# A change to a kernel

A Trainium2 kernel in raw Bass. Each change is traced through the code before it is run; then its result is given, and at the end why.

## The inputs

From the reference program:

~~~python
kernel_name = 'mk_seq_preln_d1_jaxref_r4_938cf9'
~~~

The reference program's inputs, by name, type and shape:

~~~text
L0_attn_hidden_states: float32 [8, 512, 512]
L0_attn_wq_a: float32 [384, 512]
L0_attn_q_norm_w: float32 [384]
L0_attn_wq_b: float32 [3072, 384]
L0_attn_wkv_a: float32 [192, 512]
L0_attn_kv_norm_w: float32 [128]
L0_attn_wkv_b: float32 [4096, 128]
L0_attn_wo: float32 [512, 2048]
L0_ffn_gate_w: float32 [512, 1536]
L0_ffn_up_w: float32 [512, 1536]
L0_ffn_down_w: float32 [1536, 512]
L0_ffn_gate_scale: float32 [1536]
L0_ffn_up_scale: float32 [1536]
L0_ffn_down_scale: float32 [512]
~~~

## The kernel

This version passes the check below. Parts that the changes do not touch are left out, as marked.

~~~python
from contextlib import ExitStack
import concourse.bass as bass
import numpy as np
from concourse import mybir
F32 = mybir.dt.float32
F16 = mybir.dt.float16
F8 = mybir.dt.float8e4
I32 = mybir.dt.int32
U16 = mybir.dt.uint16
ALU = mybir.AluOpType
ACT = mybir.ActivationFunctionType
AX_X = mybir.AxisListType.X
P = 128
B, S, H = 8, 512, 512
NH = 16
# ... lines 16 to 19 left out
NT = S // P
# ... lines 21 to 23 left out
HR = DR // 2
# ... lines 25 to 29 left out
KS = 2.0**6
SQ = 2.0**6
VS = 2.0**8
# ... lines 33 to 50 left out
def ffn_made(c):
# ... lines 52 to 57 stand in the diff
RSQRT_MAGIC = 0x5F3759DF
RSQRT_OPS = 9
RMS_N = RSQRT_OPS
def build(nc, x, w_a, w_pe, w_nope, w_k, w_v, w_o, norm_cols, kv_norm_row, w_ffn,
          gate_scale, up_scale, down_scale, ident_d, cos_d, sin_d, out):
    ctx = ExitStack()
    with ctx:
        def sb(name, shape, dt):
            return ctx.enter_context(nc.sbuf_tensor(name, shape, dt))
        def sem(name):
            return ctx.enter_context(nc.semaphore(name))
# ... lines 69 to 71 left out
        WVO = sb("WVO", [P, NH, 2, H], F16)
# ... lines 73 to 92 left out
        esum = sb("esum", [P, 2, NT], F32)
        dsum = sb("dsum", [P, NT], F32)
        rden = sb("rden", [P, NT], F32)
        rden_end = sb("rden_end", [P, NT], F32)
        ARENA_B = 109056
        arena = sb("arena", [P, ARENA_B // 4], F32)
        def carve(at, dt, *shape):
            size = {F32: 4, F16: 2, F8: 1, U16: 2}[dt]
            n = int(np.prod(shape))
            assert at % 4 == 0 and n * size % 4 == 0 and at + n * size <= ARENA_B, (at, shape)
            v = arena[:, at // 4:(at + n * size) // 4]
            if dt is not F32:
                v = v.bitcast(dt)
            if len(shape) == 1:
                return v
            names = "abcde"[:len(shape)]
            return v.rearrange(f"p ({' '.join(names)}) -> p {' '.join(names)}",
                               **{c: s for c, s in zip(names, shape)})
# ... lines 111 to 126 left out
        o_misc = take(6656)
# ... lines 128 to 132 left out
        KN, KPE = KRAW[:, :, 0:KL], KRAW[:, :, KL:KL + DR]
# ... lines 134 to 159 left out
        XR = carve(o_xr, F32, NT, H)
        XN = carve(o_xn, F32, NT, H)
        XT1 = carve(o_xn, F16, 2, NT, NK, P)
# ... lines 163 to 168 stand in the diff
        g_o = WVO.rearrange("p h a n -> p (h a n)").bitcast(F32).rearrange("p (h n) -> p h n", h=NH)
# ... lines 170 to 182 left out
        bank = [ctx.enter_context(nc.psum_tensor(f"bank{i}", [P, 512], F32)) for i in range(4, 8)]
        SC = ctx.enter_context(nc.psum_tensor("scores", [P, 4, 512], F32))
        BQ, BC, BO, BT = bank
        OBANK = (BO, BT, BC, BO)
        OBANK_END = (BO, BT, BC, BQ)
        VBANK_END = ((BQ[:, :], BC[:, :]), (SC[:, 0], SC[:, 1]))
        RBANK = (BO[:, :], BT[:, :])
        SETUP_KBANK = (BQ, BT, BC, BO)
# ... lines 191 to 196 stand in the diff
            "ld_id", "ld_const", "ld_ncol", "ld_a", "ld_pe", "ld_k", "ld_v", "ld_x", "ld_res", "ld_dsc",
            "stored", "turn", "c_cols", "k_scaled", "ab_psum", "vo_psum", "w_hi", "w_lo", "ab_cp", "ab_hi", "ab_lo",
# ... lines 199 to 202 left out
            "qpp", "rot4", "rot", "qpeh", "qpel",
# ... lines 204 to 214 stand in the diff
        class Chain:
            def __init__(self, eng, name, base):
                self.eng, self.sem, self.base, self.n = eng, s[name], base, 0
            def add(self, ins):
                self.n += 1
                ins.then_inc(self.sem, 1)
            def wait(self):
                self.eng.wait_ge(self.sem, self.base + self.n)
# ... lines 223 to 225 left out
        def tile(t):
            return slice(t * P, (t + 1) * P)
# ... lines 228 to 248 left out
        N_A, N_PE, N_AB, N_AB_FIRST = NK, NQ, NH // 4 * NQ, NQ
        N_W = N_A + N_PE + N_AB_FIRST
# ... lines 251 to 260 left out
        def _(sp):
# ... lines 262 to 286 left out
                sp.sem_inc(s["turn"])
# ... lines 288 to 291 left out
                sp.sem_inc(s["turn"])
# ... lines 293 to 297 left out
                sp.sem_inc(s["turn"])
# ... lines 299 to 324 left out
            def turn_input(b, p, stg):
                sp.wait_ge(s["xs"], (b + 1) * 2 * NT)
                for half in range(2):
                    two = slice(2 * half, 2 * half + 2)
                    sp.sem_inc(s["turn"])
                    sp.dma_start_transpose(XT1[:, p, two].rearrange("p t k q -> p (t k) q"),
                                           stg[:, p, two, :].rearrange("p t h -> p (t h)")).then_inc(s["xt1"], 16)
            def query_rows(a, half):
                two = slice(2 * half, 2 * half + 2)
                for p, made in enumerate(("qsh", "qsl")):
                    sp.wait_ge(s[made], a * NT + 2 * half + 2)
                    sp.sem_inc(s["turn"])
                    sp.dma_start_transpose(QT[:, p, two].rearrange("p t k q -> p (t k) q"),
                                           query_halves(a)[:, p, two, :].rearrange("p t n -> p (t n)")).then_inc(qt_t[half], 16)
            def key_rows(a):
                sp.wait_ge(s["kvh"], a + 1)
                sp.wait_ge(s["kvl"], a + 1)
                sp.sem_inc(s["turn"])
                sp.dma_start_transpose(KT.rearrange("p a (t q) -> p (a t) q", t=NT),
                                       KV.rearrange("p a t k -> p (a t k)")).then_inc(s["kt_t"], 16)
                sp.wait_ge(s["kph"], a * 2 + 2)
# ... lines 346 to 352 stand in the diff
                    if i == 6:
                        sp.wait_ge(s["qpel"], (b + 1) * N_ROT)
# ... lines 355 to 360 stand in the diff
                    if i == (2 if first else 1) and not last:
                        next_input(b)
                    if i in (11, 12) and not last:
# ... lines 364 to 369 stand in the diff
                    sp.wait_ge(s["qkv"], 2 * 2 * NT)
                    for c in range(NC_HEADS, NC_HEADS + 4):
                        weight_chunk(c)
                if not last:
# ... lines 374 to 383 left out
                    sp.wait_ge(s["qpel"], (b + 1) * N_ROT + NT)
# ... lines 385 to 392 left out
                if last:
                    sp.wait_ge(s["stored"], B * 16 * NT)
# ... lines 395 to 403 left out
            sp.dma_start(XR, x[0].rearrange("(t p) d -> p t d", p=P)).then_inc(s["ld_res"], 16)
# ... lines 405 to 408 left out
            rope_rows(1, 1)
# ... lines 410 to 417 stand in the diff
        def _(pe):
# ... lines 419 to 515 left out
            def absorb(h, g):
                if not (isinstance(g, int) and g == 0):
                    pe.wait_ge(s["qal"], g)
                if isinstance(h, int):
                    w = lambda p, j: WAB[:, p, h, tile(j)]
                else:
                    w = lambda p, j: WAB[:, p, :, :].rearrange("p h n -> p (h n)")[:, bass.ds(h * QL + j * P, P)]
                for j in range(NQ):
                    m = mul3(pe, BQ[:, :], lambda p: w(p, j), lambda p: QT[:, p, :, j, :], j == 0, j == NQ - 1)
                m.then_inc(s["qap"], 1)
            def scores(b, pair, par):
                g = b * NH + pair * 2 + par
                pe.wait_ge(s["qal"], g + 1)
                pe.wait_ge(q1_t[par], (b * (NH // 2) + pair + 1) * 16)
# ... lines 530 to 538 left out
                for t in range(NT):
                    dst = SC[:, t, :]
                    pe.matmul(dst, lhsT=Q1[:, par, tile(t)], rhs=KA[:, :], start=False, stop=False)
# ... lines 542 to 548 stand in the diff
                for j in range(NT):
                    pe.matmul(dst[:, :], lhsT=KV[:, 0, j, :], rhs=PT[:, par, 0, :, j, :], start=(j == 0), stop=False)
                    pe.matmul(dst[:, :], lhsT=KV[:, 1, j, :], rhs=PT[:, par, 0, :, j, :], start=False, stop=False)
                    m = pe.matmul(dst[:, :], lhsT=KV[:, 0, j, :], rhs=PT[:, par, 1, :, j, :], start=False,
                                  stop=(j == NT - 1))
                m.then_inc(s["ctp"], 1)
            def values_by_halves(b, par, dsts, ready=(), halves=range(2)):
                for half in halves:
                    pe.wait_ge(p_t[par][half], (b + 1) * (NH // 2) * 32)
                    if half < len(ready):
                        pe.wait_ge(*ready[half])
                    cols, two = slice(2 * half * P, 2 * half * P + 2 * P), slice(2 * half, 2 * half + 2)
                    for j in range(NT):
                        for m, (p, q) in enumerate(((0, 0), (1, 0), (0, 1))):
                            r = pe.matmul(dsts[half][:, cols], lhsT=KV[:, p, j, :], rhs=PT[:, par, q, two, j, :],
                                          start=(j == 0 and m == 0), stop=(j == NT - 1 and m == 2))
                    r.then_inc(s["ctp"], 1)
# ... lines 566 to 568 left out
            def end_project_out(b, k, half):
                h = NH - 2 + k
                for t in (2 * half, 2 * half + 1):
                    if t % 2 == 0:
                        n = b * N_CT + NH - 2 + 2 * k + t // 2 + 1
                        pe.wait_ge(s["cth"], n)
                        pe.wait_ge(s["ctl"], n)
                    pe.wait_ge(s["outr"], (b * NH + NH - 2) * NT + (t + 1 if k else 0))
                    mul3(pe, OBANK_END[t][:, :], lambda p: CT[:, p, tile(t)], lambda p: WVO[:, h, p, :], True,
                         True).then_inc(s["outp"], 1)
            def end_of_attention(b):
# ... lines 580 to 589 stand in the diff
                end_project_out(b, 0, 1)
# ... lines 591 to 593 left out
            def project_out(b, pair, par):
# ... lines 595 to 599 left out
                final = isinstance(h, int) and h == NH - 1
                n = b * N_CT + h + 1
                for t in range(NT):
                    if t == 0:
                        pe.wait_ge(s["cth"], n)
                        pe.wait_ge(s["ctl"], n)
# ... lines 606 to 614 stand in the diff
                if weights:
                    output_weights(pair * 2 + par)
                scores(b, pair, par)
                if not first:
                    values(b, *before(pair, par))
                if weights and (pair * 2 + par + 2) % 4 == 0:
                    pe.wait_ge(s["ab_lo"], (pair * 2 + par + 2) // 4 * NQ)
                if ahead:
                    absorb(pair * 2 + par + 2, b * NH + pair * 2 + par + 2)
                if not first:
                    project_out(b, *before(pair, par))
            def attention(b, last, first):
                base = b * NH
                if first:
                    pe.wait_ge(s["w_lo"], SETUP_N)
# ... lines 630 to 633 left out
                scores(b, 0, 0)
# ... lines 635 to 642 stand in the diff
                    with pe.Fori(1, NH // 2 - 1) as pair:
                        head_step(b, pair, 0)
# ... lines 645 to 648 left out
                final = NH // 2 - 1
# ... lines 650 to 654 left out
                values(b, final - 1, 1)
                lat = (b + 1) * (2 * NT)
# ... lines 657 to 668 stand in the diff
                pe.wait_ge(s["ph"], ph + 2)
# ... lines 670 to 678 left out
                pe.wait_ge(s["outr"], ph + 2)
# ... lines 680 to 776 left out
            def batch(b, last, first=False):
                attention(b, last, first)
                ffn(b, last, first)
# ... lines 780 to 790 left out
        def _(act):
# ... lines 792 to 829 left out
            def x_hi(u, tiles=range(NT)):
# ... lines 831 to 893 left out
            def qa_hi(g, par):
                act.wait_ge(s["qap"], g + 1)
                act.activation(QA[:, par, 0, :], BQ[:, :], ACT.Copy, scale=QDOWN).then_inc(s["qah"], 1)
            def probs(g, par, first):
                for t in range(NT):
                    act.wait_ge(s["shift"], NT * g + t + 1)
                    if not first and t % 2 == 0:
                        act.wait_ge(s["pl"], 2 * g - 1 + t // 2)
                    act.activation(P32[:, t, :], SC[:, t, :], ACT.Exp, scale=EXP_SCALE, bias=shift[:, t:t + 1],
                                   accum_out=esum[:, par, t:t + 1]).then_inc(s["ex"], 1)
                    act.activation(PH[:, par, t, :], SC[:, t, :], ACT.Exp, scale=EXP_SCALE,
                                   bias=shift[:, t:t + 1]).then_inc(s["ph"], 1)
            def head_step(i, base, par, chunk=None, weights=False):
                g = base + i
                if weights:
                    output_hi(i)
                probs(g, par, False)
                if chunk is not None:
# ... lines 912 to 921 stand in the diff
                if first:
                    rot_hi(b, N_ROT_FFN + 1)
                    probs(base + 1, 1, False)
                    rot_hi(b, N_ROT_FFN + 2)
                else:
# ... lines 927 to 948 stand in the diff
                        round_rest(chunk_of(i))
                    if not last:
                        latent(b + 1, k)
# ... lines 952 to 957 stand in the diff
                for i in range(2, 2 * NT - 2):
# ... lines 959 to 963 left out
            def ffn(b, last, first):
# ... lines 965 to 968 left out
                def fused_hi(c):
# ... lines 970 to 972 left out
                    act.activation(FU[:, c % 4, 0, :], FT[:, c % 2, :], ACT.Copy).then_inc(s["fh"], 1)
# ... lines 974 to 979 left out
                for c in range(NF):
# ... lines 981 to 995 left out
                    if chunk is not None:
                        round_rest(chunk)
# ... lines 998 to 1005 stand in the diff
                act.activation(WA[:, 0, k, :], g_a[:, k, :], ACT.Copy, scale=WS).then_inc(s["w_hi"], 1)
            x_hi(0)
# ... lines 1008 to 1023 left out
            act.wait_ge(s["c_cols"], 4)
# ... lines 1025 to 1032 stand in the diff
        def _(dve):
            def split_lo(dst, src, scale, hi):
                return dve.scalar_tensor_tensor(out=dst, in0=src, scalar=scale, in1=hi, op0=ALU.mult, op1=ALU.subtract)
            def weights_lo(n, src, dst, scale):
                dve.wait_ge(s["w_hi"], n + 1)
                split_lo(dst(1), src, scale, dst(0)).then_inc(s["w_lo"], 1)
# ... lines 1039 to 1100 left out
            def x_lo(u, tiles=range(NT)):
# ... lines 1102 to 1106 left out
            def next_norm(b, part):
# ... lines 1108 to 1148 left out
            def rot_products(a, n, src):
# ... lines 1150 to 1153 left out
                pair = src.rearrange("p (h d two) -> p h d two", d=HR, two=2)
# ... lines 1155 to 1159 left out
            def rot_lo(a, n):
                half, t = n // NT, n % NT
                heads = slice(half * 8, half * 8 + 8)
                dve.wait_ge(s["qpeh"], a * N_ROT + n + 1)
                hi, lo = (slice(DR * o, DR * o + DR) for o in (t % 2, 1 - t % 2))
                dve.tensor_tensor(QPE[:, heads, t, lo], rot_buf(a, n).rearrange("p (h d) -> p h d", h=NH // 2),
                                  QPE[:, heads, t, hi], ALU.subtract).then_inc(s["qpel"], 1)
# ... lines 1167 to 1198 left out
            def qa_lo(g, par):
                dve.wait_ge(s["qah"], g + 1)
                split_lo(QA[:, par, 1, :], BQ[:, :], QDOWN, QA[:, par, 0, :]).then_inc(s["qal"], 1)
            def maxima(g):
                for t in range(NT):
                    dve.wait_ge(s["sp"], NT * g + t + 1)
                    dve.tensor_reduce(mx[:, t:t + 1], SC[:, t, :], AX_X, ALU.max).then_inc(s["mxr"], 1)
                    dve.wait_ge(s["mxr"], NT * g + t + 1)
                    dve.tensor_scalar(shift[:, t:t + 1], mx[:, t:t + 1], -EXP_SCALE, LN_BOOST, ALU.mult,
                                      ALU.add).then_inc(s["shift"], 1)
# ... lines 1209 to 1215 stand in the diff
                dve.tensor_scalar(CT[:, 0, cols], src[:, cols], CS, None, ALU.mult).then_inc(s["cth"], 1)
                dve.wait_ge(s["cth"], n + 1)
                split_lo(CT[:, 1, cols], src[:, cols], CS, CT[:, 0, cols]).then_inc(s["ctl"], 1)
# ... lines 1219 to 1227 stand in the diff
                    round_chunk(chunk)
                maxima(g)
# ... lines 1230 to 1232 left out
                if part in (0, 1, 2):
                    next_norm(b, part)
                context(n - 1, slice(0, S))
# ... lines 1236 to 1242 stand in the diff
                    qa_lo(g + 2, par)
                if part in (2, 3):
# ... lines 1245 to 1248 left out
            def attention(b, last, first):
                base = b * NH
# ... lines 1251 to 1255 left out
                qa_lo(base + 2, 0)
                rot_products(b, N_ROT_FFN + 2, RBANK[N_ROT_FFN % 2])
# ... lines 1258 to 1270 stand in the diff
                g, u, n = b * NH + NH - 1, b + 1, b * N_CT + NH - 1
                cols = [slice(2 * half * P, 2 * half * P + 2 * P) for half in range(2)]
# ... lines 1273 to 1275 left out
                def stats(t):
                    dve.wait_ge(s["outr"], g * NT + t + 1)
                    ch.add(dve.bn_stats(bn[:, t, :], XR[:, t, :]))
                def norm(half):
# ... lines 1280 to 1285 left out
                    if half == 0:
# ... lines 1287 to 1297 stand in the diff
                for t in range(2):
# ... lines 1299 to 1317 left out
            def last_of_attention(b, first):
                g, u, n = b * NH + NH - 1, b + 1, b * N_CT + NH - 1
# ... lines 1320 to 1339 stand in the diff
                if first:
# ... lines 1341 to 1344 left out
                for t in range(NT):
                    add_out(g, t)
                    dve.wait_ge(s["outr"], g * NT + t + 1)
# ... lines 1348 to 1409 left out
            def batch(b, last, first=False):
                attention(b, last, first)
                if last:
                    end_of_attention(b)
                else:
                    last_of_attention(b, first)
                ffn(b, last, first)
# ... lines 1417 to 1436 left out
        def _(pool):
# ... lines 1438 to 1445 left out
            def keys_rotate(a):
                pool.wait_ge(s["lat"], (a + 1) * 2 * NT)
                kc = Chain(pool, "k_chain", a * 6)
                pair = KPE.rearrange("p t (d two) -> p t d two", two=2)
# ... lines 1450 to 1475 left out
            def absorbed_rest(m):
# ... lines 1477 to 1479 left out
                pool.tensor_tensor(dst(1), by_head(WST[:, m % 4, :]), dst(0), ALU.subtract).then_inc(s["ab_lo"], 1)
            def next_norm(b, t, stg):
                n = b * 2 * NT + 2 * t
                if t == 0:
                    pool.wait_ge(s["ln1_chain"], (b + 1) * (9 + RSQRT_OPS))
                    pool.sem_inc(s["turn"])
                pool.tensor_scalar(XN[:, t, :], XN[:, t, :], mv[:, t, 0:1], rs_x[:, t:t + 1], ALU.subtract,
                                   ALU.mult).then_inc(s["x32"], 1)
                pool.wait_ge(s["x32"], b * NT + t + 1)
                pool.sem_inc(s["turn"])
# ... lines 1490 to 1496 stand in the diff
                rotate(b, N_ROT_FFN)
                start = 7
# ... lines 1499 to 1504 stand in the diff
                    if first and 1 <= i < NC_HEADS - 1:
# ... lines 1506 to 1510 left out
            def ffn(b, last, first):
                if not last:
                    keys_rotate(b + 1)
                for c in range(NF):
# ... lines 1515 to 1520 left out
                    pool.tensor_tensor(FU[:, c % 4, 1, :], FT[:, c % 2, :], FU[:, c % 4, 0, :],
                                       ALU.subtract).then_inc(s["fl"], 1)
                    if 0 <= n < N_ROT_FFN and not last:
                        rotate(b + 1, n)
# ... lines 1525 to 1532 stand in the diff
# ... lines 1533 to 1541 left out
            rotate(0, 3)
# ... lines 1543 to 1550 stand in the diff
    inv = 1.0 / 10000.0 ** (np.arange(0, DR, 2, dtype=np.float32) / DR)
# ... lines 1552 to 1565 left out
        args.append(nc.dram_tensor(name, a.shape, mybir.dt.from_np(a.dtype), kind="ExternalInput").ap())
# ... lines 1567 to 1591 left out
~~~

## The check

Each version is built for the chip and then run in the instruction-level simulator with its race detector on. The run must end, and the outputs must be finite and agree with the reference within bounds. A version can fail by a data race, a semaphore race, a deadlock, NaN or inf, wrong values, a read of memory that it has not written, or a refusal by the build. The simulator fills memory that was never written with NaN and refuses most reads of bytes that still belong to an earlier tile. The race detector takes semaphore waits and drains, with what follows from them, as order. Queue order serves between TensorE's matmuls and transposes, except in the row-tile case below; on another engine it does not order a compute instruction's write after an earlier compute instruction's read, whatever the distance. It also counts as data races, when nothing orders them, two engines on one PSUM bank and 32-partition quadrant, reads included; two matmuls from different row tiles of one tiling mode into one bank and quadrant; and two Pool instructions in which different Q7 cores both read or both write the same 16 partitions, the cores being counted from each operand's start partition. A wait on an engine's compute instruction covers its earlier compute instructions. Most reads of SBUF or PSUM bytes last written under another tensor's name are refused, padding included.

## Change 1, to the kernel above

~~~diff
--- before.py
+++ after.py
@@ -52,6 +52,16 @@
     return ffn_chunk(c - 1) if c >= 1 else NC_HEADS - 1
 LATENTS = [("q", 0), ("k", 0), ("k", 1), ("q", 1), ("q", 2), ("k", 2), ("q", 3), ("k", 3)]
 N_CT = NH + 1
+B_PLAIN = 2
+N_DUO = NH // 2 - 1
+HB = H // 2
+N_BLK = 7
+W_B11, W_B21, W_T1, W_T2, W_T3, W_T4, W_B22 = range(N_BLK)
+N_EARLY = 4
+X_E1, X_O1, X_O2, X_S3, X_S1, X_S2, X_S4 = range(N_BLK)
+EARLY = [(X_E1, W_B11, 0, True), (X_S1, W_T1, 1, True), (X_O1, W_B21, 2, True), (X_S2, W_T2, 0, False)]
+LATE = [(X_S3, W_T3, 0, False), (X_S4, W_B22, 1, False), (X_O2, W_T4, 2, True)]
+ADDS = [(0, 0, 0), (1, 1, 1), (2, 0, 0), (0, 0, 1), (0, 1, 0), (0, 1, 1), (1, 0, 1), (2, 1, 0)]
 CHUNK_ROT = 5
 N_ROT = 2 * NT
 N_ROT_FFN = 5
@@ -163,6 +173,18 @@
         STG = carve(o_xt, F16, 2, NT, H)
         STG_FIRST = WFF[:, 3 * NK * FF - 2 * NT * H:].rearrange("p (a t h) -> p a t h", a=2, t=NT)
         assert at[0] <= ARENA_B, at[0]
+        duo = WVO.rearrange("p h a n -> p (h a n)")
+        n_blk = N_BLK * HB
+        WB = duo[:, 0:2 * n_blk].rearrange("p (a m n) -> p a m n", a=2, m=N_BLK)
+        X32 = duo[:, 2 * n_blk:4 * n_blk].bitcast(F32).rearrange("p (m n) -> p m n", m=N_BLK)
+        XP = [duo[:, (4 + 2 * q) * n_blk:(6 + 2 * q) * n_blk].rearrange("p (a m n) -> p a m n", a=2, m=N_BLK)
+              for q in range(2)]
+        assert 8 * n_blk == 2 * N_DUO * 2 * H
+        T32 = carve(o_misc, F32, 4, HB)
+        ROW = carve(o_misc, F32, 2, S)
+        rden_duo = sb("rden_duo", [P, 2, NT], F32)
+        w_duo = nc.dram_tensor("w_duo", (N_DUO, P, 2, N_BLK, HB), F16, kind="Internal").ap()
+        rows_d = nc.dram_tensor("rden_rows", (2, S), F32, kind="Internal").ap()
         wff32 = WFF[:, :].bitcast(F32)
         g_a = wff32[:, 0:NK * NA].rearrange("p (k n) -> p k n", k=NK)
         g_pe = carve(o_pt, F32, NQ, NH * DR)
@@ -191,6 +213,7 @@
         KBANK = (SC[:, 0], SC[:, 1], SC[:, 3], BO)
         QBANK = (BQ, BQ, SC[:, 2], BT)
         VBANK_LAST = (BQ, BC)
+        DBANK = (BO, BT, BC)
         def any_bank(n):
             return SC[:, n, :] if n < 4 else bank[n - 4][:, :]
         s = {n: sem(n) for n in (
@@ -204,11 +227,13 @@
             "lat", "qap", "qah", "qal", "mxr", "shift",
             "sp", "ex", "ph", "pl", "den", "rden", "ctp", "cth", "ctl", "outp", "outr",
             "gu", "th", "gt", "ft", "fh", "fl", "dn", "yt", "yo", "yv",
+            "t_plain", "t_sum", "t_hi", "t_lo", "t_out", "row_out", "x_hi", "x_sum", "x_lo", "w_early", "w_late",
         )}
         f_ld = [sem(f"f_ld{i}") for i in range(2)]
         qt_t = [sem(f"qt_t{half}") for half in range(2)]
         q1_t = [sem(f"q1_t{i}") for i in range(2)]
         p_t = [[sem(f"p_t{i}{h}") for h in range(2)] for i in range(2)]
+        row_in = [sem(f"row_in{par}") for par in range(2)]
         ld_x0 = [sem(f"ld_x0{t}") for t in range(NT)]
         ld_nope = [sem(f"ld_nope{q}") for q in range(4)]
         ld_o = [sem(f"ld_o{q}") for q in range(4)]
@@ -346,7 +371,33 @@
                 sp.wait_ge(s["kpl"], a + 1)
                 sp.sem_inc(s["turn"])
                 sp.dma_start_transpose(KAB.rearrange("p a (t q) -> p (a t) q", t=NT), KPE2).then_inc(s["kt_t"], 16)
-            def batch(b, last, first=False):
+            def plain_blocks(j):
+                if j == 0:
+                    sp.wait_ge(s["w_lo"], N_W + NH)
+                for h, n, m in ((0, 0, W_B11), (1, 0, W_B21), (1, 1, W_B22)):
+                    sp.dma_start(w_duo[j, :, :, m], WVO[:, 2 * j + h, :, n * HB:(n + 1) * HB]).then_inc(s["t_plain"], 16)
+            def sums_of_blocks(j):
+                sp.wait_ge(s["t_lo"], j + 1)
+                sp.dma_start(w_duo[j, :, :, W_T1:W_T1 + 4], WVO[:, 2 * j:2 * j + 2].rearrange(
+                    "p h a (m n) -> p h (a m) n", m=2)).then_inc(s["t_out"], 16)
+            def early_blocks(b, j):
+                if j == 0:
+                    sp.wait_ge(s["t_out"], 16 * N_DUO)
+                    sp.wait_ge(s["outp"], b * (NH * NT))
+                else:
+                    sp.wait_ge(s["outp"], b * (NH * NT) + 8 * (j - 1) + N_EARLY)
+                sp.dma_start(WB[:, :, 0:N_EARLY], w_duo[j, :, :, 0:N_EARLY]).then_inc(s["w_early"], 16)
+            def late_blocks(b, j):
+                if j > 0:
+                    sp.wait_ge(s["outp"], b * (NH * NT) + 8 * j)
+                sp.dma_start(WB[:, :, N_EARLY:], w_duo[j, :, :, N_EARLY:]).then_inc(s["w_late"], 16)
+            def row_of_head(b, i):
+                sp.wait_ge(s["rden"], b * NH + i + 1)
+                sp.dma_start(rows_d[i % 2].rearrange("(t p) -> p t", p=P), rden_duo[:, i % 2],
+                             allow_slow_non_contiguous=True).then_inc(s["row_out"], 16)
+                sp.wait_ge(s["row_out"], (b - B_PLAIN) * (16 * 2 * N_DUO) + 16 * (i + 1))
+                sp.dma_start(ROW[:, i % 2], rows_d[i % 2:i % 2 + 1].broadcast_to((P, S))).then_inc(row_in[i % 2], 16)
+            def batch(b, last, first=False, plain=False):
                 base = b * NH
                 stg = STG_FIRST if first else STG
                 for i in range(NH):
@@ -355,6 +406,21 @@
                     if i == 1:
                         sp.wait_ge(s["rot"], (b + 1) * 2 * N_ROT)
                     head(i, base, i % 2, ahead=i < NH - 2, first=first)
+                    if not plain:
+                        if i < 2 * N_DUO:
+                            row_of_head(b, i)
+                        if i == 0:
+                            early_blocks(b, 0)
+                            late_blocks(b, 0)
+                        elif i >= 4 and i % 2 == 0:
+                            early_blocks(b, i // 2 - 1)
+                        elif i >= 5:
+                            late_blocks(b, i // 2 - 1)
+                    elif not first:
+                        if i < N_DUO:
+                            plain_blocks(i)
+                        if i >= 4 and i % 2 == 0:
+                            sums_of_blocks(i // 2 - 2)
                     if i == 0 and not first:
                         sp.wait_ge(s["stored"], b * (16 * NT))
                         sp.dma_start(XR, xb[bass.ds(b, 1)].rearrange("a p t d -> (a p) t d")).then_inc(s["ld_res"], 16)
@@ -364,6 +430,8 @@
                         turn_input(b, i - 11, stg)
                     if first and 1 <= i <= NC_HEADS - 2:
                         weight_chunk(chunk_of(i) + 2)
+                if plain and not first:
+                    sums_of_blocks(N_DUO - 1)
                 sp.wait_ge(s["ctp"], (b + 1) * N_CT)
                 sp.dma_start(DSC, down_scale.rearrange("(a d) -> a d", a=1).broadcast_to((P, H))).then_inc(s["ld_dsc"], 16)
                 if first:
@@ -410,8 +478,9 @@
             output_matrix(1)
             output_matrix(2)
             output_matrix(3)
-            batch(0, False, first=True)
-            with sp.Fori(1, B - 1) as b:
+            batch(0, False, first=True, plain=True)
+            batch(1, False, plain=True)
+            with sp.Fori(B_PLAIN, B - 1) as b:
                 batch(b, False)
             batch(B - 1, True)
         @block.tensor
@@ -542,7 +611,11 @@
                     mul3(pe, dst, lambda p: QA[:, par, p, tile(t)], lambda p: KT[:, p, :], False, True).then_inc(s["sp"], 1)
             def values(b, pair, par, dst=BC):
                 g, n = b * NH + pair * 2 + par, b * N_CT + pair * 2 + par
-                if not (isinstance(g, int) and g == 0 or dst is BQ):
+                if b >= B_PLAIN and dst is BC:
+                    h = pair * 2 + par
+                    pe.wait_ge(s["cth"], n)
+                    pe.wait_ge(s["outr"], b * (NH * NT) + (0 if h < 3 else 8 * ((h - 3) // 2) + (3 if h % 2 else 8)))
+                elif not (isinstance(g, int) and g == 0 or dst is BQ):
                     pe.wait_ge(s["outr"], g * NT)
                 for half in range(2):
                     pe.wait_ge(p_t[par][half], (b * (NH // 2) + pair + 1) * 32)
@@ -580,10 +653,12 @@
                 final = NH // 2 - 1
                 scores(b, final, 0)
                 values(b, final - 1, 1)
+                duo_late(b, N_DUO - 2)
                 scores(b, final, 1)
-                project_out(b, final - 1, 1)
+                duo_early(b, N_DUO - 1)
+                duo_late(b, N_DUO - 1)
                 ph = (b * NH + NH - 1) * NT
-                values_by_halves(b, 0, VBANK_END[0], ((s["qal"], b * NH + NH), (s["outr"], (b * NH + NH - 2) * NT - 1)))
+                values_by_halves(b, 0, VBANK_END[0], ((s["qal"], b * NH + NH), (s["outr"], (b * NH + NH - 2) * NT)))
                 last = ((s["ph"], ph + 1), (s["ph"], ph + 2))
                 end_project_out(b, 0, 0)
                 values_by_halves(b, 1, VBANK_END[1], last, (0,))
@@ -606,9 +681,49 @@
                     if t == 2 and final:
                         pe.wait_ge(s["cth"], n + 1)
                         pe.wait_ge(s["ctl"], n + 1)
+                    if t < 3 and b >= B_PLAIN and not final:
+                        pe.wait_ge(s["outr"], g * NT + (t - 2))
                     if t == 3:
                         pe.wait_ge(s["outr"], g * NT + 1)
                     mul3(pe, OBANK[t][:, :], lambda p: CT[:, p, tile(t)], w, True, True).then_inc(s["outp"], 1)
+            def duo_product(j, x, w, k, start):
+                for t in range(2):
+                    dst = DBANK[k][:, t * HB:(t + 1) * HB]
+                    for m, (p, q) in enumerate(((0, 0), (0, 1), (1, 0))):
+                        r = pe.matmul(dst, lhsT=XP[j % 2][:, p, x, tile(t)], rhs=WB[:, q, w, :],
+                                      start=(start and t == 0 and m == 0), stop=(m == 2), skip_group_check=True)
+                return r
+            def duo_early(b, j):
+                n, base = (b - B_PLAIN) * N_DUO + j + 1, b * (NH * NT) + 8 * j
+                pe.wait_ge(s["w_early"], 16 * n)
+                pe.wait_ge(s["ctl"], b * N_CT + 2 * j + 2)
+                pe.wait_ge(s["outr"], base)
+                for k, (x, w, bk, start) in enumerate(EARLY):
+                    if x == X_S1:
+                        pe.wait_ge(s["x_lo"], n)
+                    if x == X_O1:
+                        pe.wait_ge(s["cth"], b * N_CT + min(2 * j + 3, 2 * N_DUO))
+                    if x == X_S2:
+                        pe.wait_ge(s["outr"], base + 1)
+                    duo_product(j, x, w, bk, start).then_inc(s["outp"], 1)
+            def duo_late(b, j):
+                n, base = (b - B_PLAIN) * N_DUO + j + 1, b * (NH * NT) + 8 * j
+                pe.wait_ge(s["w_late"], 16 * n)
+                pe.wait_ge(s["outr"], base + 4)
+                for k, (x, w, bk, start) in enumerate(LATE):
+                    if x == X_O2:
+                        pe.wait_ge(s["cth"], b * N_CT + min(2 * j + 4, 2 * N_DUO))
+                    duo_product(j, x, w, bk, start).then_inc(s["outp"], 2 if x == X_S3 else 1)
+            def duo_step(b, i, ahead=True):
+                pair, par = i // 2, i % 2
+                scores(b, pair, par)
+                values(b, *before(pair, par))
+                if ahead:
+                    absorb(i + 2, b * NH + i + 2)
+                if i >= 3 and i % 2:
+                    duo_early(b, (i - 3) // 2)
+                elif i >= 4:
+                    duo_late(b, (i - 4) // 2)
             def before(pair, par):
                 return (pair, 0) if par else (pair - 1, 1)
             def head_step(b, pair, par, first=False, ahead=True, weights=False):
@@ -635,8 +750,14 @@
                 absorb(2, base + 2)
                 for n in range(N_ROT_FFN + 1, N_ROT):
                     rotated_ahead(b, n)
-                head_step(b, 0, 1)
-                if first:
+                if b >= B_PLAIN:
+                    for i in range(1, NH - 2):
+                        duo_step(b, i)
+                else:
+                    head_step(b, 0, 1)
+                if b >= B_PLAIN:
+                    pass
+                elif first:
                     for i in range(2, NH - 2):
                         head_step(b, i // 2, i % 2, weights=True)
                 else:
@@ -657,12 +778,19 @@
                 pe.wait_ge(s["xt1"], (b + 1) * 64)
                 pe.wait_ge(s["qal"], base + NH)
                 latent("q", 0)
+                if b >= B_PLAIN:
+                    duo_late(b, N_DUO - 2)
                 scores(b, final, 1)
                 if first:
                     pe.wait_ge(s["w_lo"], N_W + NH)
-                project_out(b, final - 1, 1)
+                if b >= B_PLAIN:
+                    duo_early(b, N_DUO - 1)
+                else:
+                    project_out(b, final - 1, 1)
                 pe.wait_ge(s["lat"], lat + 1)
                 values(b, final, 0, BQ)
+                if b >= B_PLAIN:
+                    duo_late(b, N_DUO - 1)
                 ph = (base + NH - 1) * NT
                 pe.wait_ge(s["ph"], ph + 1)
                 latent("k", 0)
@@ -912,10 +1040,29 @@
                     round_half(chunk)
                     round_rest(chunk)
                 qa_hi(g + 2, par)
-            def attention(b, last, first):
+            def sum_hi(j):
+                act.wait_ge(s["t_sum"], 10 * (j + 1))
+                act.wait_ge(s["outp"], (NH + 2 * j + 2) * NT)
+                act.wait_ge(s["t_plain"], 16 * 3 * (j + 1))
+                act.activation(WVO[:, 2 * j].rearrange("p a n -> p (a n)"), T32.rearrange("p m n -> p (m n)"),
+                               ACT.Copy).then_inc(s["t_hi"], 1)
+            def context_hi(b, i):
+                j = i // 2
+                act.wait_ge(s["cth"], b * N_CT + i + 1)
+                if i % 2 == 0:
+                    act.wait_ge(s["outp"], b * (NH * NT) + 8 * j - 8)
+                x = slice(X_E1, X_E1 + 1) if i % 2 == 0 else slice(X_O1, X_O2 + 1)
+                act.activation(XP[j % 2][:, 0, x], X32[:, x], ACT.Copy).then_inc(s["x_hi"], 1)
+            def duo_step(b, i):
+                probs(b * NH + i, i % 2, False)
+                context_hi(b, i - 1)
+                qa_hi(b * NH + i + 2, i % 2)
+            def attention(b, last, first, plain):
                 base = b * NH
                 if not first:
                     act.wait_ge(s["yo"], b * NT)
+                if not plain:
+                    act.wait_ge(s["t_out"], 16 * N_DUO)
                 probs(base, 0, True)
                 qa_hi(base + 2, 0)
                 rot_hi(b, N_ROT_FFN)
@@ -927,22 +1074,29 @@
                     probs(base + 1, 1, False)
                     for n in range(N_ROT_FFN + 1, N_ROT):
                         rot_hi(b, n)
+                    if not plain:
+                        context_hi(b, 0)
                 qa_hi(base + 3, 1)
                 if first:
                     round_half(0)
                     round_rest(0)
                     for i in range(2, NH - 2):
                         head_step(i, base, i % 2, chunk=chunk_of(i), weights=True)
+                elif plain:
+                    for i in range(2, NH - 2):
+                        head_step(i, base, i % 2)
+                        if i >= 3 and i % 2:
+                            sum_hi((i - 3) // 2)
                 else:
-                    with act.Fori(1, NH // 2 - 1) as pair:
-                        i = pair * 2
-                        head_step(i, base, 0)
-                        head_step(i + 1, base, 1)
+                    for i in range(2, NH - 2):
+                        duo_step(b, i)
                 for k in range(2):
                     i = NH - 2 + k
                     if first and k == 0:
                         output_hi(i)
                     probs(base + i, k, False)
+                    if not plain and k == 0:
+                        context_hi(b, i - 1)
                     if first and k == 0:
                         output_hi(NH - 1)
                         round_half(chunk_of(i))
@@ -952,6 +1106,8 @@
                 if first:
                     round_half(chunk_of(NH - 1))
                     round_rest(chunk_of(NH - 1))
+                elif plain:
+                    sum_hi(N_DUO - 1)
                 if last:
                     x_hi(b + 1)
                     return
@@ -998,8 +1154,8 @@
                 if not last:
                     qa_hi((b + 1) * NH, 0)
                     qa_hi((b + 1) * NH + 1, 1)
-            def batch(b, last, first=False):
-                attention(b, last, first)
+            def batch(b, last, first=False, plain=False):
+                attention(b, last, first, plain)
                 ffn(b, last, first)
             act.wait_ge(s["ld_a"], 16)
             for k in range(N_A):
@@ -1025,8 +1181,9 @@
             for j in range(1, N_PE):
                 rope_weights_hi(j)
             setup_queries_and_keys()
-            batch(0, False, first=True)
-            with act.Fori(1, B - 1) as b:
+            batch(0, False, first=True, plain=True)
+            batch(1, False, plain=True)
+            with act.Fori(B_PLAIN, B - 1) as b:
                 batch(b, False)
             batch(B - 1, True)
         @block.vector
@@ -1209,7 +1366,8 @@
             def sums_of_head(g, par, to=rden):
                 dve.wait_ge(s["ex"], NT * g + NT)
                 dve.tensor_scalar(dsum[:], esum[:, par, :], KS * VS * CS, None, ALU.mult).then_inc(s["den"], 1)
-                dve.wait_ge(s["den"], g + 1)
+                b, i = g // NH, g % NH
+                dve.wait_ge(s["den"], g + 1 - 2 * N_DUO * max(0, b - B_PLAIN + (1 if b >= B_PLAIN and i >= NH - 2 else 0)))
                 dve.reciprocal(to[:], dsum[:]).then_inc(s["rden"], 1)
             def context(n, cols, src=BC):
                 dve.wait_ge(s["ctp"], n + 1)
@@ -1219,9 +1377,59 @@
             def add_out(g, t, banks=OBANK, by=rden):
                 if t == 0:
                     dve.wait_ge(s["rden"], g + 1)
+                    if g >= B_PLAIN * NH and g % NH == 2 * N_DUO:
+                        dve.wait_ge(s["outr"], g * NT)
                 dve.wait_ge(s["outp"], g * NT + t + 1)
                 dve.scalar_tensor_tensor(out=XR[:, t, :], in0=banks[t][:, :], scalar=by[:, t:t + 1],
                                          in1=XR[:, t, :], op0=ALU.mult, op1=ALU.add).then_inc(s["outr"], 1)
+            def row_of_sums(b, i):
+                g, par = b * NH + i, i % 2
+                dve.wait_ge(s["ex"], NT * g + NT)
+                dve.reciprocal(rden_duo[:, par], esum[:, par, :]).then_inc(s["rden"], 1)
+            def context_by_row(b, i):
+                n, j, par, k = b * N_CT + i, i // 2, i % 2, (b - B_PLAIN) * N_DUO + i // 2
+                dve.wait_ge(s["ctp"], n + 1)
+                dve.wait_ge(row_in[par], 16 * (k + 1))
+                if par == 0 and k > 0:
+                    dve.wait_ge(s["x_lo"], k)
+                x = X32[:, X_O1:X_O2 + 1] if par else X32[:, X_E1:X_S3 + 1:X_S3 - X_E1]
+                dve.tensor_tensor(x, BC[:, :].rearrange("p (m n) -> p m n", m=2),
+                                  ROW[:, par].rearrange("p (m n) -> p m n", m=2), ALU.mult).then_inc(s["cth"], 1)
+            def context_lo(b, i):
+                j, par = i // 2, i % 2
+                dve.wait_ge(s["x_hi"], (b - B_PLAIN) * 2 * N_DUO + i + 1)
+                x = slice(X_O1, X_O2 + 1) if par else slice(X_E1, X_E1 + 1)
+                dve.tensor_tensor(XP[j % 2][:, 1, x], X32[:, x], XP[j % 2][:, 0, x], ALU.subtract).then_inc(s["ctl"], 1)
+            def add_block(b, j, k):
+                base = b * (NH * NT) + 8 * j
+                if j == 0 and k == 0:
+                    dve.wait_ge(s["ld_res"], b * 16 + 16)
+                dve.wait_ge(s["outp"], base + k + 1)
+                if k in (2, 7):
+                    dve.wait_ge(s["outr"], base + (1 if k == 2 else 5))
+                bk, i, n = ADDS[k]
+                to = XR[:, 2 * i:2 * i + 2, n * HB:(n + 1) * HB]
+                dve.scalar_tensor_tensor(out=to, in0=DBANK[bk][:, :].rearrange("p (t n) -> p t n", t=2),
+                                         scalar=1.0 / (KS * VS), in1=to, op0=ALU.mult, op1=ALU.add).then_inc(s["outr"], 1)
+            def duo_adds(b, i):
+                if i >= 3 and i % 2:
+                    for k in range(N_EARLY):
+                        add_block(b, (i - 3) // 2, k)
+                elif i >= 4:
+                    for k in range(N_EARLY, 8):
+                        add_block(b, (i - 4) // 2, k)
+            def duo_step(b, i, part=None):
+                g = b * NH + i
+                maxima(g)
+                if part in (0, 1, 2):
+                    next_norm(b, part)
+                context_by_row(b, i - 1)
+                row_of_sums(b, i)
+                qa_lo(g + 2, i % 2)
+                context_lo(b, i - 1)
+                if part in (2, 3):
+                    next_norm(b, part + 1)
+                duo_adds(b, i)
             def head_step(i, b, par, ahead=True, chunk=None, part=None, weights=False, rot=None):
                 g, n = b * NH + i, b * N_CT + i
                 if chunk is not None:
@@ -1236,7 +1444,7 @@
                 if rot is not None:
                     rot_lo(b, rot)
                 if i == 1:
-                    dve.wait_ge(s["ld_res"], b * NH + 16)
+                    dve.wait_ge(s["ld_res"], b * 16 + 16)
                 for t in range(NT):
                     add_out(g - 1, t)
                 if ahead:
@@ -1258,13 +1466,23 @@
                 rot_lo(b, N_ROT_FFN)
                 if first:
                     head_step(1, b, 1, chunk=chunk_of(1), rot=N_ROT_FFN + 1)
+                elif b < B_PLAIN:
+                    head_step(1, b, 1)
+                    for n in range(N_ROT_FFN + 1, N_ROT):
+                        rot_lo(b, n)
                 else:
-                    head_step(1, b, 1)
+                    if b == B_PLAIN:
+                        dve.wait_ge(s["t_out"], 16 * N_DUO)
+                    row_of_sums(b, 0)
+                    duo_step(b, 1)
                     for n in range(N_ROT_FFN + 1, N_ROT):
                         rot_lo(b, n)
                 start = 4 if first else 3
                 for i in range(2, NH - 2):
                     part = i - start if 0 <= i - start < 4 and not last else None
+                    if b >= B_PLAIN:
+                        duo_step(b, i, part)
+                        continue
                     head_step(i, b, i % 2, chunk=chunk_of(i) if first else None, part=part,
                               weights=first, rot=N_ROT_FFN + 2 if first and i == 2 else None)
             def end_of_attention(b):
@@ -1287,11 +1505,12 @@
                         dve.wait_ge(s["pl"], (b + 1) * 2 * NH)
                     layer_norm(XN2, XR, two)
                 maxima(g - 1)
-                sums_of_head(g - 2, 1)
-                context(n - 2, slice(0, S))
+                context_by_row(b, NH - 3)
+                context_lo(b, NH - 3)
+                duo_adds(b, NH - 2)
                 maxima(g)
-                for t in range(NT):
-                    add_out(g - 2, t)
+                duo_adds(b, NH - 1)
+                duo_adds(b, NH)
                 sums_of_head(g - 1, 0)
                 for half in range(2):
                     context(n - 1 + half, cols[half], VBANK_END[0][half])
@@ -1320,20 +1539,30 @@
                 if first:
                     round_chunk(chunk_of(NH - 2))
                 maxima(g - 1)
-                sums_of_head(g - 2, 1)
+                if b >= B_PLAIN:
+                    context_by_row(b, NH - 3)
+                    context_lo(b, NH - 3)
+                    duo_adds(b, NH - 2)
+                else:
+                    sums_of_head(g - 2, 1)
                 if first:
                     output_lo(NH - 2)
-                context(n - 2, slice(0, S))
+                if b < B_PLAIN:
+                    context(n - 2, slice(0, S))
                 if first:
                     output_lo(NH - 1)
                 maxima(g)
-                for t in range(NT):
+                if b >= B_PLAIN:
+                    duo_adds(b, NH - 1)
+                for t in range(NT if b < B_PLAIN else 0):
                     add_out(g - 2, t)
                 if first:
                     clip_chunk(chunk_of(NH - 2))
                     join_chunk(chunk_of(NH - 2))
                 sums_of_head(g - 1, 0)
                 context(n - 1, slice(0, S), BQ)
+                if b >= B_PLAIN:
+                    duo_adds(b, NH)
                 for t in range(NT):
                     add_out(g - 1, t)
                 sums_of_head(g, 1)
@@ -1490,7 +1719,53 @@
                 pool.tensor_copy(stg[:, 0, t, :], XN[:, t, :]).then_inc(s["xs"], 1)
                 pool.wait_ge(s["xs"], n + 1)
                 pool.tensor_tensor(stg[:, 1, t, :], XN[:, t, :], stg[:, 0, t, :], ALU.subtract).then_inc(s["xs"], 1)
-            def attention(b, last, first):
+            def block_sums(j):
+                k, e, o = 10 * j, WVO[:, 2 * j], WVO[:, 2 * j + 1]
+                half = lambda v, p, n: v[:, p, n * HB:(n + 1) * HB]
+                t1, t2, t3, t4 = (T32[:, m] for m in range(4))
+                def step(to, x, y, op, after):
+                    if after:
+                        pool.wait_ge(s["t_sum"], k + after)
+                    pool.tensor_tensor(to, x, y, op).then_inc(s["t_sum"], 1)
+                if j == 0:
+                    pool.wait_ge(s["w_lo"], N_W + NH)
+                else:
+                    pool.wait_ge(s["t_hi"], j)
+                    pool.wait_ge(s["t_lo"], j)
+                step(t1, half(e, 0, 1), half(e, 0, 0), ALU.subtract, 0)
+                step(t4, half(e, 1, 1), half(e, 1, 0), ALU.subtract, 0)
+                step(t1, t1, t4, ALU.add, 2)
+                step(t3, half(o, 0, 1), half(e, 0, 1), ALU.subtract, 0)
+                step(t4, half(o, 1, 1), half(e, 1, 1), ALU.subtract, 3)
+                step(t3, t3, t4, ALU.add, 5)
+                step(t2, half(o, 0, 1), t1, ALU.subtract, 3)
+                step(t2, t2, half(o, 1, 1), ALU.add, 7)
+                step(t4, half(o, 0, 0), t2, ALU.subtract, 8)
+                step(t4, t4, half(o, 1, 0), ALU.add, 9)
+            def block_sums_lo(j):
+                pool.wait_ge(s["t_hi"], j + 1)
+                flat = lambda h: WVO[:, 2 * j + h].rearrange("p a n -> p (a n)")
+                pool.tensor_tensor(flat(1), T32.rearrange("p m n -> p (m n)"), flat(0), ALU.subtract).then_inc(s["t_lo"], 1)
+            def context_sums(b, j):
+                k, n = (b - B_PLAIN) * (5 * N_DUO) + 5 * j, b * N_CT + 2 * j
+                def step(to, x, y, op, after):
+                    if after:
+                        pool.wait_ge(s["x_sum"], k + after)
+                    pool.tensor_tensor(to, x, y, op).then_inc(s["x_sum"], 1)
+                pool.wait_ge(s["cth"], n + 2)
+                pool.wait_ge(s["outp"], b * (NH * NT) + 8 * j - 8)
+                x = [X32[:, m] for m in range(N_BLK)]
+                step(x[X_S1], x[X_S3], x[X_O2], ALU.add, 0)
+                step(x[X_S3], x[X_E1], x[X_S3], ALU.subtract, 1)
+                step(x[X_S2], x[X_S1], x[X_E1], ALU.subtract, 0)
+                step(x[X_S4], x[X_O1], x[X_S2], ALU.subtract, 3)
+                pool.wait_ge(s["x_sum"], k + 4)
+                pool.sem_inc(s["turn"])
+                pool.tensor_copy(XP[j % 2][:, 0, X_S3:], X32[:, X_S3:]).then_inc(s["x_sum"], 1)
+                pool.wait_ge(s["x_sum"], k + 5)
+                pool.tensor_tensor(XP[j % 2][:, 1, X_S3:], X32[:, X_S3:], XP[j % 2][:, 0, X_S3:],
+                                   ALU.subtract).then_inc(s["x_lo"], 1)
+            def attention(b, last, first, plain):
                 base = b * NH
                 if first:
                     pool.wait_ge(s["ab_lo"], 7)
@@ -1499,6 +1774,13 @@
                 stg = STG_FIRST if first else STG
                 for i in range(NH):
                     head(base + i, i % 2)
+                    if not plain and i >= 2 and i % 2 == 0:
+                        context_sums(b, i // 2 - 1)
+                    if plain and not first and i >= 2:
+                        if i % 2 == 0:
+                            block_sums(i // 2 - 1)
+                        else:
+                            block_sums_lo(i // 2 - 1)
                     if i == 0:
                         for n in range(N_ROT_FFN + 1, N_ROT):
                             rotate(b, n)
@@ -1525,8 +1807,8 @@
                 for t in range(2 if last else NT):
                     pool.wait_ge(s["yt"], b * NT + t + 1)
                     pool.tensor_tensor(XR[:, t, :], XR[:, t, :], YT[:, t], ALU.add).then_inc(s["yo"], 1)
-            def batch(b, last, first=False):
-                attention(b, last, first)
+            def batch(b, last, first=False, plain=False):
+                attention(b, last, first, plain)
                 ffn(b, last, first)
             pool.wait_ge(s["ld_k"], 32)
             pool.tensor_tensor(g_k, g_k, g_kn.unsqueeze(1).broadcast_to((P, NH, KL)), ALU.mult).then_inc(s["k_scaled"], 1)
@@ -1543,8 +1825,9 @@
             for m in range(5, N_AB):
                 absorbed_rest(m)
             rotate(0, NT)
-            batch(0, False, first=True)
-            with pool.Fori(1, B - 1) as b:
+            batch(0, False, first=True, plain=True)
+            batch(1, False, plain=True)
+            with pool.Fori(B_PLAIN, B - 1) as b:
                 batch(b, False)
             batch(B - 1, True)
 def _tables():
~~~

### Trace

1. Hunks in diff order.
   - Constants: 7 weight and 7 activation blocks, EARLY/LATE products, ADDS.
   - Buffers: `WB`, `X32`, `XP` over `WVO`; `T32`, `ROW` at `o_misc`; `rden_duo`; DRAM `w_duo`, `rows_d`.
   - `DBANK` = (BO, BT, BC); new semaphores, among them `t_plain`, `t_out`, `row_in[2]`, `w_early`, `w_late`.
   - SP: `plain_blocks`, `sums_of_blocks`, early/late loads, `row_of_head`; batch 1 peeled, loop from 2.
   - PE: `values` waits, `duo_*`, batch ends. ACT: `sum_hi`, `context_hi`. DVE: `row_of_sums`, `context_by_row`, `context_lo`, `add_block`, a changed `den` count. Pool: `block_sums`, `block_sums_lo`, `context_sums`.

2. Algebra. With A = [E1 O1; E2 O2] and B = [B11 B12; B21 B22], the pool makes T1=B12-B11, T3=B22-B12, T2=B22-T1, T4=B21-T2. It makes S1=E2+O2, S3=E1-E2, S2=S1-E1, S4=O1-S2, with E2 first standing in slot X_S3. Bank 0 holds P1, then P1+S2T2, then +S3T3; bank 1 holds S1T1, then +S4B22; bank 2 holds O1B21, then O2T4. ADDS gives C11 = k0+k2, C22 = k1+k5, C12 = k3+k6, C21 = k4+k7. With `T4` negated the signs all come out plus. The scale 1/(KS*VS) matches 1/esum in ROW. Values agree.

3. Counts. `outp` per pair: 4 early, then 2+1+1 late, 8 in all, as two heads gave. `outr`: 8 adds. `den` for b=2, i=14: g+1=47, minus 14, 33; actual 32+1=33. For b=3: 63-28=35; actual 34+1. `rden`: 14 rows plus 2 per batch. All agree.

4. Is BC shared safely between contexts and products? `values` of head 3 waits outr 3 (k=2 has read BC); head 4 waits 8; head 5 waits 11; head 13 waits 43, after `duo_early(5)`'s third add. The reverse: `duo_early(0)` waits cth 3 before writing BC, `duo_late(0)` waits 4. The first matmul of each new bank clears the bits of the whole bank, and t=1 then overwrites its own columns; S2, S3, S4 accumulate on set bits, as the Trainium skill's PSUM page says of `first_mm`. Closed.

5. Add order on XR: k=2 waits outr base+1, k=7 base+5; k=5 and k=6 follow late products that waited base+4; a new pair follows `outr >= base`. Closed.

6. Rows. The `rows_d` write for i is followed by `row_out >= 16*(i+1)`, one in flight at a time. The next use of the same parity waits on `rden` of i+2, which DVE raises after `context_by_row(i)` consumed the earlier ROW. `row_in` is split by parity. Closed.

7. XP parity: `context_hi` at even i and the pool wait outp `8j-8`, the end of pair j-2; for j=0 that is b*64-8, the end of the previous batch's pair 6. X32: even contexts wait `x_lo >= k`, and DVE's own `context_lo` waited `x_hi`. Closed. The overlay is 8*7*256 = 14336 elements, equal to 14 heads of 1024; heads 14 and 15 stay apart. WB's first load waits all 112 of `t_out` and outp 128. Closed.

8. Deadlock in a middle step, i=4: DVE runs maxima, context 3, row 4, qa_lo, context_lo 3, late adds 0. ACT's `context_hi(3)` precedes its `qa_hi`, and cth for 3 precedes DVE's `qa_lo`. PE's late(0) needs `w_late` issued at SP i=0. SP's `early_blocks(1)` at i=4 waits outp 4, issued by PE at step 3. At the end SP i=14 waits 44 (early 5, step 13) and i=15 waits 48 (late 5, before scores 15). No cycle in the printed lines. Users of `o_misc` besides T32 and ROW are left out.

9. Weight preparation in batch 1. SP at heads i=0..6 runs `plain_blocks(i)`: three DMAs from `WVO[:, 2*j + h, ...]`, each `.then_inc(s["t_plain"], 16)`. SP never waits on `t_plain`. ACT in `sum_hi(j)`, reached at head 2j+3, does `act.wait_ge(s["t_plain"], 16 * 3 * (j + 1))` and then overwrites `WVO[:, 2*j]`; the pool, behind `t_hi`, overwrites `WVO[:, 2*j+1]`.
   Which DMAs can supply the 48 that `sum_hi(0)` waits for? By that point SP may have issued j=0 to 3: twelve DMAs, up to 192 increments. Nothing holds j=1's DMAs until j=0's have landed. SP's waits between them are in `head`, whose body is left out, in `sums_of_blocks`, which begins only at i=4, in `next_input`, and on `stored`, `rot` and `qpel`. No printed line reads `t_plain` anywhere but in `sum_hi`.

10. Does queue order settle it? All are plain DMAs from SP. The Trainium skill's DMA page says completion is not FIFO per issuing engine, that a DMA splits over up to 16 SDMA engines finishing independently, and that two DMAs in flight on one semaphore let a wait for the earlier total pass on the later one's increments; its advice is one semaphore per in-flight slot. So 48 can be reached while one of pair 0's reads is unfinished.
   The same shape for pair 1: the wait for 96 with up to 18 DMAs issued. Only j=6 waits the full 336 and is sound.

11. Is the consequence harmless? Unfinished pair-0 DMAs read `WVO[:, 0, :, 0:256]` while ACT writes fp16 T values there, so B11 in `w_duo` could be corrupted. The `outp` wait orders only PE's reads, and `t_sum` only the pool's. Nothing else orders the DMA read before the write.
   Contrast inside the kernel: `ld_x0`, `ld_nope`, `ld_o`, `f_ld`, `p_t` and the new `row_in` are split into several semaphores, while `t_out` is waited on only at its total of 112, and `w_early`, `w_late` have one load in flight. `t_plain` alone is waited on at partial totals with more DMAs in flight.

12. Other points. `then_inc(..., 2)` on a matmul is unusual beside the skill's overview, which speaks of compute increments of 1; waits on base+5 and base+6 both remain reachable. `b >= B_PLAIN` needs integer b on PE and DVE; neither engine's outer loop line is changed, which fits unrolled batches, but those lines are left out.

13. Weighing. The arithmetic, counts, banks and new hand-overs close. The partial wait on `t_plain` does not: different DMAs' increments can meet it, and the overwrite of `WVO` rests on it. The same fault is also a possible data race, but the ambiguous wait is met first. The forecast is a semaphore race at `sum_hi`'s wait in batch 1; the remaining doubt is whether the detector keeps same-queue DMA increments in order.

Verdict before the run: it fails with a semaphore race (chance of passing: 32 in 100).

### Result

The version passed the check. It also gave the right result on a Trainium2 chip.

## Why change 1 passed

A near version failed with a data race:

~~~text
RaceCondition: Single-core race (core 0)
READ(arena) without proper synchronization with prior op WRITE(arena) which is DVE instruction #1215, but this READ is only synchronized with DVE instructions through #1214.
Prior Instruction I-20518 : DVE TensorScalarPtr wait:S[outp]>=183 out=[dt.float32@arena_set+19328:[[27264, 128], [512, 2], [1, 256]]] in=[dt.float32@bank7_set:[[512, 128], [1, 512]], 0.00006103515625, dt.float32@arena_set+19328:[[27264, 128], [512, 2], [1, 256]]] op0=AluOpType.mult reverse0=False op1=AluOpType.add reverse1=False apply_transpose=False is_tensor_scalar_addr=False is_scalar_tensor_tensor=True is_tensor_tensor_scan=False negate_second_output=False  update:S[outr]++1
[cut]
~~~

From that version to this one:

~~~diff
--- before.py
+++ after.py
@@ -1378,4 +1378,6 @@
                 if t == 0:
                     dve.wait_ge(s["rden"], g + 1)
+                    if g >= B_PLAIN * NH and g % NH == 2 * N_DUO:
+                        dve.wait_ge(s["outr"], g * NT)
                 dve.wait_ge(s["outp"], g * NT + t + 1)
                 dve.scalar_tensor_tensor(out=XR[:, t, :], in0=banks[t][:, :], scalar=by[:, t:t + 1],
~~~

The easiest break is where pair 6's block adds hand `XR` to head 14's tile-wise `add_out`. In batch 2 the message's write waits `outp>=183`. With `base` = 2·64 + 48 = 176 this is k=6, `ADDS[6]` = (1, 0, 1): tiles 0 and 1, columns 256 to 511, matching the printed `[512, 2], [1, 256]`. Head 14's first `add_out` reads all of `XR[:, 0, :]`.

Without the added wait, its order comes through `outp`. `project_out` for t=0 waits `g*NT + (t-2)` = 184 - 2 = 182, which covers adds k=0 to 5 and leaves k=6 out. That fits "through #1214" against #1215. The reader is cut from the message, but the one wait that the repair adds stands in front of `add_out` at t=0 of head 14.

The line `dve.wait_ge(s["outr"], g * NT)` waits 184 = 176 + 8, all adds of pair 6. The deciding rule is the check's: DVE program order does not make a read after a write safe without a semaphore wait or a drain.

In the kernel before the change, every add used whole tiles, and PE waited `outr` at `g*NT + 1` only before t=3. DVE's tile-0 read for head 14 was ordered by PE's waits on `cth` and `ctl` before t=0, because DVE ran head 14's `context` after all adds of head 13. For head 14 the change runs `duo_adds(b, NH)` after `context(n - 1, slice(0, S), BQ)`, so those waits no longer cover k=4 to 7.

The trace in hindsight. Step 11 went wrong: "The `outp` wait orders only PE's reads". `sum_hi` waits `outp` at `(NH + 2 * j + 2) * NT` before `t_plain`. Those products need `values` of head 2j+1, which waits `p_t`. SP's transposes for that head likely follow `plain_blocks(j)`, issued after head j, so the later DMAs of `t_plain` need not be what admits ACT. Accepting this chain rests on the transposes' increments landing, on each ring of SP's queue, after the earlier packets' reads and writes. On the chip, the skill's DMA page says a semaphore increment lands after earlier writes of that SDMA engine, so it holds if the transposes use all 16 engines (not run separately).

Step 10 quoted the rule that completion is not FIFO without following that chain. Step 13's "the overwrite of `WVO` rests on it" falls with step 11, and so does its forecast of a semaphore race.

Step 5 closed `XR` at "a new pair follows `outr >= base`" and never visited pair 6 to head 14, where `g % NH == 2 * N_DUO` is printed.

To carry over. When adds to a buffer change shape partway through, recount the transitive wait at the hand-over from block adds to whole-tile adds. Before calling a shared DMA count ambiguous, follow the waits that stand in front of it on the same engine.
